# A change to a kernel

A Trainium2 kernel in Tile for eight cores. Each change is traced through the code before it is run; then its result is given, and at the end why.

## The inputs

From the reference program:

~~~python
kernel_name = 'mk_adj_preln_d2_adj_r2_608ef7'
_drawn_inputs = setup_float32
def setup_float32(seed: int=0):
    np.random.seed(seed)
    _w = jnp.asarray
    def _rec_inputs():
        import jax
        import jax.numpy as jnp
        _gk = jax.random.key(0)
        x = -0.0002928 + 1 * jax.random.normal(jax.random.fold_in(_gk, 1), (4096, 256), jnp.float32)
        _a = jax.random.bernoulli(jax.random.fold_in(_gk, 2), 0.000976562, (4096, 4096))
        _a = jnp.logical_or(_a, jnp.swapaxes(_a, -1, -2))
        _a = jnp.logical_or(_a, jnp.eye(4096, dtype=bool))
        _af = _a.astype(jnp.float32)
        adj = _af
        return (x, adj)
    x, adj = _rec_inputs()
    def _L0_gnn_setup():
        import jax, jax.numpy as jnp
        import numpy as np
        N = 4096
        D = 256
        L = 2
        NEG_SLOPE = 0.01
        def _gat_layer(x, W, adj):
            proj = x @ W
            Wh, Ws = jnp.split(proj, 2, axis=-1)
            scores = Wh @ Ws.T
            a = jax.nn.softmax(scores, axis=-1) * adj
            out = a @ Wh
            out = out + x
            return jax.nn.leaky_relu(out, NEG_SLOPE)
        key = jax.random.key(0)
        k1, k2, k3 = jax.random.split(key, 3)
        inputs = jax.random.normal(k1, (N, D), dtype=jnp.float32)
        adj = jax.random.randint(k2, (N, N), 0, 2).astype(jnp.float32)
        W_stack = jax.random.normal(k3, (L, D, 2 * D), dtype=jnp.float32) * (1.0 / np.sqrt(D))
        return {'inputs': inputs, 'adj': adj, 'W_stack': W_stack}
    _L0_gnn_all = _L0_gnn_setup()
    _L0_gnn_in = {k: v for k, v in _L0_gnn_all.items() if k in ('W_stack',)}
    del _L0_gnn_all
    def _L1_gnn_setup():
        import jax, jax.numpy as jnp
        import numpy as np
        N = 4096
        IN_C = 256
        OUT_C = 256
        key = jax.random.key(0)
        k1, k2, k3 = jax.random.split(key, 3)
        adj_matrix = jax.random.uniform(k1, (N, N), dtype=jnp.float32)
        x = jax.random.uniform(k2, (N, IN_C), dtype=jnp.float32)
        weight = jax.random.uniform(k3, (IN_C, OUT_C), dtype=jnp.float32) / 4 - 0.125
        return {'x': x, 'adj_matrix': adj_matrix, 'weight': weight}
    _L1_gnn_all = _L1_gnn_setup()
    _L1_gnn_in = {k: v for k, v in _L1_gnn_all.items() if k in ('weight',)}
    del _L1_gnn_all
    return {'x': x, 'adj': adj, 'L0_gnn_W_stack': _L0_gnn_in['W_stack'], 'L1_gnn_weight': _L1_gnn_in['weight']}
def setup_float32(seed=0):
    import zlib
    import numpy as np
    out = dict(_drawn_inputs(seed))
    spreads = {}
    factors = {'L0_gnn_W_stack': 3.848}
    for name, (base, spread) in spreads.items():
        noise = np.random.default_rng([zlib.crc32(name.encode()), seed]).standard_normal(out[name].shape)
        drawn = base * np.exp(spread * noise) if base else spread * noise
        out[name] = jnp.asarray(drawn.astype(out[name].dtype))
    for name, factor in factors.items():
        out[name] = (out[name] * factor).astype(out[name].dtype)
    return out
def setup_inputs():
    return {k: jnp.asarray(v).astype(jnp.bfloat16) for k, v in setup_float32(0).items()}
~~~

## The kernel

This version passes the check below.

~~~python
from contextlib import ExitStack
import concourse.bass as bass
import concourse.tile as tile
from concourse import mybir
BF = mybir.dt.bfloat16
HF = mybir.dt.float16
F32 = mybir.dt.float32
AF = mybir.ActivationFunctionType
ALU = mybir.AluOpType
AX = mybir.AxisListType
ET = mybir.EngineType
N, D, R, T = 4096, 256, 8, 4
P = 128
EPS = 1e-5
SLOPE = 0.01
def input_shard_spec():
    rows = (("core_a", "core_b", "hbm"), None)
    return {"x": rows, "adj": rows}
def kernel(tc, ins, outs):
    nc = tc.nc
    out = outs[0]
    with ExitStack() as es_:
        pool = lambda name, bufs: es_.enter_context(tc.sbuf_pool(name=name, bufs=bufs))
        pspool = lambda name, bufs: es_.enter_context(tc.psum_pool(name=name, bufs=bufs))
        const, keep, work, ework = pool("const", 1), pool("keep", 1), pool("work", 2), pool("ework", 3)
        adjp, small, snd_p = pool("adjp", 3), pool("small", 3), pool("snd_p", 3)
        ps_s, ps_t, ps_o = pspool("ps_s", 2), pspool("ps_t", 2), pspool("ps_o", 2)
        kv = [[keep.tile([P, R, 512], HF, name=f"kv{l}_{c}") for c in range(T)] for l in range(2)]
        gg = [keep.tile([P, R, D], HF, name=f"gg{c}") for c in range(T)]
        og = [keep.tile([P, R, D], BF, name=f"og{c}") for c in range(T)]
        cc = es_.enter_context(tc.collective(
            replica_groups=[list(range(R))], shared_outs=[a[:] for a in (*kv[0], *kv[1], *gg, *og)], sems=16,
        ))
        es_.enter_context(tc.manual_schedule(engines={ET.PE, ET.DVE, ET.Activation, ET.Pool, ET.SP}))
        nc.scalar.preload_act_table_set("natural_log_exp_and_others")
        x0 = keep.tile([P, T, D], BF, name="x0")
        nc.sync.dma_start(out=x0[:], in_=ins["x"].rearrange("(t p) d -> p t d", p=P))
        wst = [const.tile([P, 2, 512], BF, name=f"wst{l}") for l in range(2)]
        wv = ins["L0_gnn_W_stack"].rearrange("l (k p) e -> l p k e", p=P)
        nc.sync.dma_start(out=wst[0][:], in_=wv[0])
        adj = [None] * T
        def load_adj(t):
            adj[t] = adjp.tile([P, N], BF, name="adj")
            (nc.sync if t == 0 else nc.gpsimd).dma_start(out=adj[t][:], in_=ins["adj"][t * P:(t + 1) * P, :])
        load_adj(0)
        zw = const.tile([P, 512], BF, name="zw")
        nc.vector.memset(zw[:], 0.0)
        ident = const.tile([P, P], BF, name="ident")
        nc.gpsimd.memset(ident[:], 0.0)
        nc.gpsimd.affine_select(
            out=ident[:], in_=ident[:], compare_op=ALU.not_equal, fill=1.0, base=0,
            pattern=[[-1, P]], channel_multiplier=1,
        )
        identh = const.tile([P, P], HF, name="identh")
        nc.vector.tensor_copy(identh[:], ident[:])
        eps_t = const.tile([P, 1], F32, name="eps_t")
        nc.vector.memset(eps_t[:], EPS)
        warm = ps_o.tile([P, 512], F32, name="o")
        for _ in range(9):
            nc.tensor.matmul(warm[:], zw[:, 0:P], zw[:], start=True, stop=True)
        at = [[keep.tile([P, R, P], BF, name=f"at{t}_{c}") for c in range(T)] for t in range(T)]
        resid = [[keep.tile([P, D], HF, name=f"res{l}_{t}") for t in range(T)] for l in range(2)]
        xr = [keep.tile([P, D], F32, name=f"xr{t}") for t in range(T)]
        qt = [[keep.tile([P, 2, P], HF, name=f"qt{l}_{t}") for t in range(T)] for l in range(2)]
        gown = [keep.tile([P, D], HF, name=f"gown{t}") for t in range(T)]
        dinv = keep.tile([P, T], F32, name="dinv")
        ldinv = keep.tile([P, T], F32, name="ldinv")
        deg = keep.tile([P, T], F32, name="deg")
        def bcast(dst, src, sem):
            inc = cc.remote_dma_broadcast_einops(dst[:], src[:], remote_sem=cc.sems[sem], repeat="R p f -> S p R f")
            cc.wait_inc(cc.sems[sem], inc, acquire=[dst[:]])
        def proj_a(l, t):
            tp = ps_o.tile([P, 2, P], HF, name="o")
            for k in range(2):
                nc.tensor.transpose(tp[:, k, :], resid[l][t][:, k * P:(k + 1) * P], identh[:])
            hT = work.tile([P, 2, P], HF, name="hT")
            nc.scalar.activation(out=hT[:], in_=tp[:], func=AF.Copy)
            return hT
        def proj_b(l, t, hT):
            pj = ps_o.tile([P, 512], F32, name="o")
            for k in range(2):
                nc.tensor.matmul(pj[:, 0:D], hT[:, k, :], wst[l][:, k, 0:D], start=k == 0, stop=k == 1)
            for m in range(2):
                for k in range(2):
                    nc.tensor.matmul(
                        pj[:, D + m * P:D + (m + 1) * P], wst[l][:, k, D + m * P:D + (m + 1) * P], hT[:, k, :],
                        start=k == 0, stop=k == 1,
                    )
            snd = snd_p.tile([P, 512], HF, name="snd")
            nc.scalar.activation(out=snd[:], in_=pj[:], func=AF.Copy)
            bcast(kv[l][t], snd, l * T + t)
            return snd
        def proj_c(l, t, snd):
            tq = ps_o.tile([P, 2, P], HF, name="o")
            for k in range(2):
                nc.tensor.transpose(tq[:, k, :], snd[:, k * P:(k + 1) * P], identh[:])
            nc.scalar.activation(out=qt[l][t][:], in_=tq[:], func=AF.Copy)
        def adj_tr(t, c):
            tp = ps_t.tile([P, R, P], BF, name="tp")
            for r in range(R):
                o = r * 512 + c * P
                nc.tensor.transpose(tp[:, r, :], adj[t][:, o:o + P], ident[:])
            nc.scalar.activation(out=at[t][c][:], in_=tp[:], func=AF.Copy)
        mv = small.tile([P, T, 2], F32, name="mv0")
        lv = small.tile([P, T], F32, name="lv0")
        sc = small.tile([P, T], F32, name="sc0")
        for t in range(T):
            bst = small.tile([P, 6], F32, name="ln_st")
            nc.vector.bn_stats(out=bst[:], in_=x0[:, t, :])
            nc.vector.bn_aggr(out=mv[:, t, :], in_=bst[:])
        cent = [work.tile([P, D], F32, name="f32p" if t % 2 else "f32w") for t in range(T)]
        for a, b in ((0, 1), (1, T)):
            nc.scalar.activation(out=lv[:, a:b], in_=mv[:, a:b, 1], func=AF.Ln, bias=eps_t[:])
            nc.scalar.activation(out=sc[:, a:b], in_=lv[:, a:b], func=AF.Exp, scale=-0.5)
        for t in range(T):
            nc.vector.tensor_scalar(
                out=cent[t][:], in0=x0[:, t, :], scalar1=mv[:, t, 0:1], scalar2=0.0, op0=ALU.subtract, op1=ALU.max
            )
            nc.vector.tensor_scalar(out=resid[0][t][:], in0=cent[t][:], scalar1=sc[:, t:t + 1], scalar2=None, op0=ALU.mult)
        snds = []
        hT = proj_a(0, 0)
        for t in range(T):
            nxt = proj_a(0, t + 1) if t + 1 < T else None
            snds.append(proj_b(0, t, hT))
            hT = nxt
        for t in range(T):
            proj_c(0, t, snds[t])
            adj_tr(0, t)
        nc.gpsimd.dma_start(out=wst[1][:], in_=wv[1])
        load_adj(1)
        wg = const.tile([P, 2, D], BF, name="wg")
        nc.gpsimd.dma_start(out=wg[:], in_=ins["L1_gnn_weight"].rearrange("(k p) e -> p k e", p=P))
        load_adj(2)
        def degree_ops(t):
            da = work.tile([P, D], F32, name="da")
            yield lambda: nc.gpsimd.tensor_tensor(out=da[:], in0=adj[t][:, 0:D], in1=adj[t][:, D:2 * D], op=ALU.add)
            for b in range(2, N // D):
                yield lambda b=b: nc.gpsimd.tensor_tensor(out=da[:], in0=da[:], in1=adj[t][:, b * D:(b + 1) * D], op=ALU.add)
            yield lambda: nc.vector.reduce_sum(deg[:, t:t + 1], da[:], axis=AX.X)
        st = {}
        def s_stage(l, t, c):
            s = ps_s.tile([P, 1024], F32, name="s")
            if (l, t) not in st:
                st[l, t] = dict(nm=small.tile([P, T], F32, name="nm"), ls=small.tile([P, T], F32, name="ls"), obs=[], n=0, np=0)
            d = st[l, t]
            i = d["n"]
            d["n"] += 1
            nm = d["nm"]
            hm = small.tile([P, 2], F32, name="hm")
            for h in range(2):
                for k in range(2):
                    nc.tensor.matmul(
                        s[:, h * 512:(h + 1) * 512], qt[l][t][:, k, :],
                        kv[l][c][:, h * 4:(h + 1) * 4, D + k * P:D + (k + 1) * P], start=k == 0, stop=k == 1,
                    )
                nc.vector.reduce_max(hm[:, h:h + 1], s[:, h * 512:(h + 1) * 512], axis=AX.X, negate=True)
            nc.vector.tensor_tensor(out=nm[:, i:i + 1], in0=hm[:, 0:1], in1=hm[:, 1:2], op=ALU.min)
            e = ework.tile([P, 1024], HF, name="e")
            nc.scalar.activation(out=e[:], in_=s[:], func=AF.Exp, bias=nm[:, i:i + 1], accum_out=d["ls"][:, i:i + 1])
            return e
        def t_stage(l, t, c, e):
            tp = ps_t.tile([P, R, P], HF, name="tp")
            for r in range(R):
                nc.tensor.transpose(tp[:, r, :], e[:, r * P:(r + 1) * P], identh[:])
            pt = ework.tile([P, R, P], HF, name="pt")
            nc.vector.tensor_tensor(out=pt[:], in0=tp[:], in1=at[t][c][:], op=ALU.mult)
            return pt
        def o_stage(l, t, c, pt):
            o = ps_o.tile([P, D], F32, name="o")
            for r in range(R):
                nc.tensor.matmul(o[:], pt[:, r, :], kv[l][c][:, r, 0:D], start=r == 0, stop=r == R - 1)
            obs = st[l, t]["obs"]
            if len(obs) < T - 1:
                ob = work.tile([P, D], F32, name=f"ob{len(obs)}")
                nc.scalar.activation(out=ob[:], in_=o[:], func=AF.Copy)
                obs.append(ob)
                return None
            return o
        def weights_a(l, t):
            d = st[l, t]
            d["nmin"] = small.tile([P, 1], F32, name="nmin")
            nc.vector.tensor_reduce(out=d["nmin"][:], in_=d["nm"][:], axis=AX.X, op=ALU.min)
            d["w"] = small.tile([P, T], F32, name="w")
            nc.scalar.activation(out=d["w"][:], in_=d["nm"][:], func=AF.Exp, scale=-1.0, bias=d["nmin"][:])
        def weights_b(l, t):
            d = st[l, t]
            junk = small.tile([P, T], F32, name="junk")
            lt = small.tile([P, 1], F32, name="lt")
            nc.vector.scalar_tensor_tensor(
                out=junk[:], in0=d["w"][:], scalar=1.0, in1=d["ls"][:],
                op0=ALU.mult, op1=ALU.mult, accum_out=lt[:],
            )
            rl = small.tile([P, 1], F32, name="rl")
            nc.vector.reciprocal(rl[:], lt[:])
            wl = small.tile([P, T], F32, name="wl")
            nc.vector.tensor_scalar(out=wl[:], in0=d["w"][:], scalar1=rl[:], scalar2=None, op0=ALU.mult)
            d["wl"] = wl
            d["acc"] = resid[l][t]
        def partial(l, t):
            d = st[l, t]
            for i in range(d["np"], len(d["obs"])):
                ob = d["obs"][i]
                d["np"] += 1
                na = work.tile([P, D], F32, name="f32w")
                nc.gpsimd.tensor_scalar(out=ob[:], in0=ob[:], scalar1=d["wl"][:, i:i + 1], scalar2=0.0, op0=ALU.mult, op1=ALU.add)
                nc.gpsimd.tensor_tensor(out=na[:], in0=ob[:], in1=d["acc"][:], op=ALU.add)
                d["acc"] = na
        def finish(l, t, o):
            d = st[l, t]
            pre = work.tile([P, D], F32, name="f32p")
            nc.vector.scalar_tensor_tensor(
                out=pre[:], in0=o[:], scalar=d["wl"][:, T - 1:T], in1=d["acc"][:], op0=ALU.mult, op1=ALU.add
            )
            if l == 0:
                nc.vector.scalar_tensor_tensor(out=resid[1][t][:], in0=pre[:], scalar=SLOPE, in1=pre[:], op0=ALU.mult, op1=ALU.max)
                return
            xo = work.tile([P, D], F32, name="f32p")
            nc.vector.scalar_tensor_tensor(out=xo[:], in0=pre[:], scalar=SLOPE, in1=pre[:], op0=ALU.mult, op1=ALU.max)
            nc.vector.tensor_tensor(out=xr[t][:], in0=xo[:], in1=x0[:, t, :], op=ALU.add)
            bst = small.tile([P, 6], F32, name="ln_st")
            nc.vector.bn_stats(out=bst[:], in_=xr[t][:])
            mv = small.tile([P, 2], F32, name="g_mv")
            nc.vector.bn_aggr(out=mv[:], in_=bst[:])
            lv = small.tile([P, 1], F32, name="g_lv")
            nc.scalar.activation(out=lv[:], in_=mv[:, 1:2], func=AF.Ln, bias=eps_t[:])
            sc = small.tile([P, 1], F32, name="g_sc")
            nc.scalar.activation(out=sc[:], in_=lv[:], func=AF.Exp, scale=-0.5, bias=ldinv[:, t:t + 1])
            d["g"] = (mv, sc)
        def finish_g(t):
            mv, sc = st[1, t]["g"]
            nb = small.tile([P, 1], F32, name="g_nb")
            nc.vector.scalar_tensor_tensor(out=nb[:], in0=mv[:, 0:1], scalar=-1.0, in1=sc[:], op0=ALU.mult, op1=ALU.mult)
            nc.scalar.activation(out=gown[t][:], in_=xr[t][:], func=AF.Relu, scale=sc[:], bias=nb[:])
            bcast(gg[t], gown[t], 8 + t)
        items = [(0, t, c) for t in range(T) for c in range(T)]
        items += [(1, *a) for a in ((0, 0), (0, 1), (0, 2), (1, 0), (1, 1), (0, 3), (1, 2), (1, 3))]
        items += [(1, t, c) for t in (2, 3) for c in range(T)]
        last_of = {(l, t): max(n for n, i in enumerate(items) if i[:2] == (l, t)) for l in range(2) for t in range(T)}
        zt = [None, None]
        def z_own(pr):
            z = zt[pr] = ps_s.tile([P, 2, 2, P], F32, name="s")
            for q in range(2):
                for m in range(2):
                    nc.tensor.matmul(
                        z[:, q, m, :], gown[pr * 2 + q][:, m * P:(m + 1) * P],
                        identh[:], start=q == 0 and m == 0, stop=False, skip_group_check=True,
                    )
        def z_part(t, c):
            z = zt[t // 2]
            for r in range(R):
                for m in range(2):
                    nc.tensor.matmul(
                        z[:, t % 2, m, :], gg[c][:, r, m * P:(m + 1) * P], at[t][c][:, r, :],
                        start=False, stop=False, skip_group_check=True,
                    )
        def z_fin(t):
            zb = work.tile([P, 2, P], HF, name="zb")
            nc.vector.tensor_copy(zb[:], zt[t // 2][:, t % 2])
            po = ps_o.tile([P, D], F32, name="o")
            for k in range(2):
                nc.tensor.matmul(po[:], zb[:, k, :], wg[:, k, :], start=k == 0, stop=k == 1)
            rl = work.tile([P, D], F32, name="f32w")
            nc.scalar.activation(out=rl[:], in_=po[:], func=AF.Relu, scale=dinv[:, t:t + 1])
            fo = work.tile([P, D], BF, name="fo")
            nc.vector.tensor_tensor(out=fo[:], in0=rl[:], in1=xr[t][:], op=ALU.add)
            bcast(og[t], fo, 12 + t)
            nc.sync.dma_start(out=out.rearrange("(r t p) d -> t p r d", r=R, t=T)[t], in_=og[t][:])
        dq = [op for t in range(T) for op in degree_ops(t)]
        NI = len(items)
        es, pts = {}, {}
        pend_a, pend_b, pend_c, pend_g = [], [], [], []
        es[0] = s_stage(*items[0])
        for n in range(NI + 2):
            prev = n - 2
            lt_prev = items[prev][:2] if prev >= 0 and last_of[items[prev][:2]] == prev else None
            lt_cur = items[n][:2] if n < NI and last_of[items[n][:2]] == n else None
            if n == 6:
                load_adj(3)
            if lt_cur:
                weights_a(*lt_cur)
            if n + 1 < NI:
                es[n + 1] = s_stage(*items[n + 1])
            if pend_a:
                l_, t_ = pend_a.pop(0)
                pend_b.append((l_, t_, proj_a(l_, t_)))
            elif pend_c:
                proj_c(*pend_c.pop(0))
            if pend_g:
                finish_g(pend_g.pop(0))
            if lt_cur:
                weights_b(*lt_cur)
            if prev >= 0:
                o = o_stage(*items[prev], pts.pop(prev))
                if lt_cur:
                    partial(*lt_cur)
                if items[n - 1:n] and last_of[items[n - 1][:2]] == n - 1:
                    partial(*items[n - 1][:2])
                if o is not None:
                    finish(*lt_prev, o)
                    if lt_prev[0] == 0:
                        pend_a.append((1, lt_prev[1]))
                    else:
                        pend_g.append(lt_prev[1])
            if n < NI:
                pts[n] = t_stage(*items[n], es.pop(n))
            if pend_b:
                l_, t_, hT_ = pend_b.pop(0)
                pend_c.append((l_, t_, proj_b(l_, t_, hT_)))
            if 4 <= n + 2 < 16:
                adj_tr(*items[n + 2][1:])
            for _ in range(5):
                if dq and n >= 1:
                    dq.pop(0)()
            if n == 18:
                d1 = small.tile([P, T], F32, name="d1")
                nc.scalar.activation(out=d1[:], in_=deg[:], func=AF.Ln, bias=1.0)
                nc.scalar.activation(out=dinv[:], in_=d1[:], func=AF.Exp, scale=-0.5)
                nc.vector.tensor_scalar(out=ldinv[:], in0=d1[:], scalar1=-0.5, scalar2=None, op0=ALU.mult)
        finish_g(pend_g.pop(0))
        z_own(0)
        for t in range(2):
            for c in range(3):
                z_part(t, c)
        z_part(0, 3)
        z_own(1)
        z_part(1, 3)
        z_fin(0)
        z_part(2, 0)
        z_fin(1)
        for c in range(1, 4):
            z_part(2, c)
        z_part(3, 0)
        z_fin(2)
        for c in range(1, 4):
            z_part(3, c)
        z_fin(3)
~~~

## The check

Each version is built for the chip and then run in the instruction-level simulator with its race detector on. The run must end, and the outputs must be finite and agree with the reference within bounds. A version can fail by a data race, a semaphore race, a deadlock, NaN or inf, wrong values, a read of memory that it has not written, or a refusal by the build. The simulator fills memory that was never written with NaN and refuses most reads of bytes that still belong to an earlier tile. Tile gives a tile its slot at its first write; tiles of one tag take their slots in the order in which the code first writes them, while other ready work may be reordered; a deadlock over slots is found when the kernel is built.

## Change 1, to the kernel above

~~~diff
--- before.py
+++ after.py
@@ -23,13 +23,13 @@
         pool = lambda name, bufs: es_.enter_context(tc.sbuf_pool(name=name, bufs=bufs))
         pspool = lambda name, bufs: es_.enter_context(tc.psum_pool(name=name, bufs=bufs))
         const, keep, work, ework = pool("const", 1), pool("keep", 1), pool("work", 2), pool("ework", 3)
-        adjp, small, snd_p = pool("adjp", 3), pool("small", 3), pool("snd_p", 3)
-        ps_s, ps_t, ps_o = pspool("ps_s", 2), pspool("ps_t", 2), pspool("ps_o", 2)
+        adjp, small, snd_p, hTp = pool("adjp", 3), pool("small", 3), pool("snd_p", 4), pool("hTp", 4)
+        ps_s, ps_t, ps_o = pspool("ps_s", 4), pspool("ps_t", 2), pspool("ps_o", 2)
         kv = [[keep.tile([P, R, 512], HF, name=f"kv{l}_{c}") for c in range(T)] for l in range(2)]
         gg = [keep.tile([P, R, D], HF, name=f"gg{c}") for c in range(T)]
-        og = [keep.tile([P, R, D], BF, name=f"og{c}") for c in range(T)]
+        og = [kv[0][c][:, 0:4, :].rearrange("p a (b f) -> p (a b) f", b=2).bitcast(BF) for c in range(T)]
         cc = es_.enter_context(tc.collective(
-            replica_groups=[list(range(R))], shared_outs=[a[:] for a in (*kv[0], *kv[1], *gg, *og)], sems=16,
+            replica_groups=[list(range(R))], shared_outs=[a[:] for a in (*kv[0], *kv[1], *gg)], sems=16,
         ))
         es_.enter_context(tc.manual_schedule(engines={ET.PE, ET.DVE, ET.Activation, ET.Pool, ET.SP}))
         nc.scalar.preload_act_table_set("natural_log_exp_and_others")
@@ -41,8 +41,9 @@
         adj = [None] * T
         def load_adj(t):
             adj[t] = adjp.tile([P, N], BF, name="adj")
-            (nc.sync if t == 0 else nc.gpsimd).dma_start(out=adj[t][:], in_=ins["adj"][t * P:(t + 1) * P, :])
+            nc.sync.dma_start(out=adj[t][:], in_=ins["adj"][t * P:(t + 1) * P, :])
         load_adj(0)
+        load_adj(1)
         zw = const.tile([P, 512], BF, name="zw")
         nc.vector.memset(zw[:], 0.0)
         ident = const.tile([P, P], BF, name="ident")
@@ -66,15 +67,20 @@
         dinv = keep.tile([P, T], F32, name="dinv")
         ldinv = keep.tile([P, T], F32, name="ldinv")
         deg = keep.tile([P, T], F32, name="deg")
+        degh = keep.tile([P, T, 2], F32, name="degh")
         def bcast(dst, src, sem):
-            inc = cc.remote_dma_broadcast_einops(dst[:], src[:], remote_sem=cc.sems[sem], repeat="R p f -> S p R f")
-            cc.wait_inc(cc.sems[sem], inc, acquire=[dst[:]])
-        def proj_a(l, t):
-            tp = ps_o.tile([P, 2, P], HF, name="o")
+            dst = dst if isinstance(dst, bass.AP) else dst[:]
+            inc = cc.remote_dma_broadcast_einops(dst, src[:], remote_sem=cc.sems[sem], repeat="R p f -> S p R f")
+            cc.wait_inc(cc.sems[sem], inc, acquire=[dst])
+        def proj_a(l, t, early=False):
+            tp = ps_s.tile([P, 2, P], HF, name="s") if early else ps_o.tile([P, 2, P], HF, name="o")
             for k in range(2):
                 nc.tensor.transpose(tp[:, k, :], resid[l][t][:, k * P:(k + 1) * P], identh[:])
-            hT = work.tile([P, 2, P], HF, name="hT")
-            nc.scalar.activation(out=hT[:], in_=tp[:], func=AF.Copy)
+            hT = hTp.tile([P, 2, P], HF, name="hT")
+            if early:
+                nc.vector.tensor_copy(hT[:], tp[:])
+            else:
+                nc.scalar.activation(out=hT[:], in_=tp[:], func=AF.Copy)
             return hT
         def proj_b(l, t, hT):
             pj = ps_o.tile([P, 512], F32, name="o")
@@ -95,12 +101,15 @@
             for k in range(2):
                 nc.tensor.transpose(tq[:, k, :], snd[:, k * P:(k + 1) * P], identh[:])
             nc.scalar.activation(out=qt[l][t][:], in_=tq[:], func=AF.Copy)
-        def adj_tr(t, c):
+        def adj_tr(t, c, dve=False):
             tp = ps_t.tile([P, R, P], BF, name="tp")
             for r in range(R):
                 o = r * 512 + c * P
                 nc.tensor.transpose(tp[:, r, :], adj[t][:, o:o + P], ident[:])
-            nc.scalar.activation(out=at[t][c][:], in_=tp[:], func=AF.Copy)
+            if dve:
+                nc.vector.tensor_copy(at[t][c][:], tp[:])
+            else:
+                nc.scalar.activation(out=at[t][c][:], in_=tp[:], func=AF.Copy)
         mv = small.tile([P, T, 2], F32, name="mv0")
         lv = small.tile([P, T], F32, name="lv0")
         sc = small.tile([P, T], F32, name="sc0")
@@ -117,31 +126,31 @@
                 out=cent[t][:], in0=x0[:, t, :], scalar1=mv[:, t, 0:1], scalar2=0.0, op0=ALU.subtract, op1=ALU.max
             )
             nc.vector.tensor_scalar(out=resid[0][t][:], in0=cent[t][:], scalar1=sc[:, t:t + 1], scalar2=None, op0=ALU.mult)
-        snds = []
-        hT = proj_a(0, 0)
-        for t in range(T):
-            nxt = proj_a(0, t + 1) if t + 1 < T else None
-            snds.append(proj_b(0, t, hT))
-            hT = nxt
+        hTs = [proj_a(0, t, True) for t in range(T)]
+        snds = [proj_b(0, t, hTs[t]) for t in range(T)]
+        nc.sync.dma_start(out=wst[1][:], in_=wv[1])
+        wg = const.tile([P, 2, D], BF, name="wg")
+        nc.sync.dma_start(out=wg[:], in_=ins["L1_gnn_weight"].rearrange("(k p) e -> p k e", p=P))
         for t in range(T):
             proj_c(0, t, snds[t])
-            adj_tr(0, t)
-        nc.gpsimd.dma_start(out=wst[1][:], in_=wv[1])
-        load_adj(1)
-        wg = const.tile([P, 2, D], BF, name="wg")
-        nc.gpsimd.dma_start(out=wg[:], in_=ins["L1_gnn_weight"].rearrange("(k p) e -> p k e", p=P))
-        load_adj(2)
+            adj_tr(0, t, t % 2 == 1)
+        da = [keep.tile([P, D], F32, name=f"da{t}") for t in range(2, T)]
+        def degree_dve(t, h):
+            junk = const.tile([P, 2048], BF, name="djunk")
+            nc.vector.tensor_scalar(
+                out=junk[:], in0=adj[t][:, h * 2048:(h + 1) * 2048], scalar1=1.0, scalar2=0.0,
+                op0=ALU.mult, op1=ALU.add, accum_out=degh[:, t, h:h + 1],
+            )
         def degree_ops(t):
-            da = work.tile([P, D], F32, name="da")
-            yield lambda: nc.gpsimd.tensor_tensor(out=da[:], in0=adj[t][:, 0:D], in1=adj[t][:, D:2 * D], op=ALU.add)
+            a = da[t - 2]
+            yield lambda: nc.gpsimd.tensor_tensor(out=a[:], in0=adj[t][:, 0:D], in1=adj[t][:, D:2 * D], op=ALU.add)
             for b in range(2, N // D):
-                yield lambda b=b: nc.gpsimd.tensor_tensor(out=da[:], in0=da[:], in1=adj[t][:, b * D:(b + 1) * D], op=ALU.add)
-            yield lambda: nc.vector.reduce_sum(deg[:, t:t + 1], da[:], axis=AX.X)
+                yield lambda b=b: nc.gpsimd.tensor_tensor(out=a[:], in0=a[:], in1=adj[t][:, b * D:(b + 1) * D], op=ALU.add)
         st = {}
         def s_stage(l, t, c):
-            s = ps_s.tile([P, 1024], F32, name="s")
+            s = [ps_s.tile([P, 512], F32, name="s") for _ in range(2)]
             if (l, t) not in st:
-                st[l, t] = dict(nm=small.tile([P, T], F32, name="nm"), ls=small.tile([P, T], F32, name="ls"), obs=[], n=0, np=0)
+                st[l, t] = dict(nm=small.tile([P, T], F32, name="nm"), ls=small.tile([P, 2 * T], F32, name="ls"), obs=[], n=0)
             d = st[l, t]
             i = d["n"]
             d["n"] += 1
@@ -150,18 +159,21 @@
             for h in range(2):
                 for k in range(2):
                     nc.tensor.matmul(
-                        s[:, h * 512:(h + 1) * 512], qt[l][t][:, k, :],
+                        s[h][:], qt[l][t][:, k, :],
                         kv[l][c][:, h * 4:(h + 1) * 4, D + k * P:D + (k + 1) * P], start=k == 0, stop=k == 1,
                     )
-                nc.vector.reduce_max(hm[:, h:h + 1], s[:, h * 512:(h + 1) * 512], axis=AX.X, negate=True)
+                nc.vector.reduce_max(hm[:, h:h + 1], s[h][:], axis=AX.X, negate=True)
             nc.vector.tensor_tensor(out=nm[:, i:i + 1], in0=hm[:, 0:1], in1=hm[:, 1:2], op=ALU.min)
-            e = ework.tile([P, 1024], HF, name="e")
-            nc.scalar.activation(out=e[:], in_=s[:], func=AF.Exp, bias=nm[:, i:i + 1], accum_out=d["ls"][:, i:i + 1])
+            e = [ework.tile([P, 512], HF, name=f"e{h}") for h in range(2)]
+            for h in range(2):
+                nc.scalar.activation(
+                    out=e[h][:], in_=s[h][:], func=AF.Exp, bias=nm[:, i:i + 1], accum_out=d["ls"][:, h * T + i:h * T + i + 1]
+                )
             return e
         def t_stage(l, t, c, e):
             tp = ps_t.tile([P, R, P], HF, name="tp")
             for r in range(R):
-                nc.tensor.transpose(tp[:, r, :], e[:, r * P:(r + 1) * P], identh[:])
+                nc.tensor.transpose(tp[:, r, :], e[r // 4][:, (r % 4) * P:(r % 4 + 1) * P], identh[:])
             pt = ework.tile([P, R, P], HF, name="pt")
             nc.vector.tensor_tensor(out=pt[:], in0=tp[:], in1=at[t][c][:], op=ALU.mult)
             return pt
@@ -180,31 +192,30 @@
             d = st[l, t]
             d["nmin"] = small.tile([P, 1], F32, name="nmin")
             nc.vector.tensor_reduce(out=d["nmin"][:], in_=d["nm"][:], axis=AX.X, op=ALU.min)
-            d["w"] = small.tile([P, T], F32, name="w")
-            nc.scalar.activation(out=d["w"][:], in_=d["nm"][:], func=AF.Exp, scale=-1.0, bias=d["nmin"][:])
+            d["w"] = small.tile([P, 2, T], F32, name="w")
+            for h in range(2):
+                nc.scalar.activation(out=d["w"][:, h, :], in_=d["nm"][:], func=AF.Exp, scale=-1.0, bias=d["nmin"][:])
         def weights_b(l, t):
             d = st[l, t]
-            junk = small.tile([P, T], F32, name="junk")
+            junk = small.tile([P, 2 * T], F32, name="junk")
             lt = small.tile([P, 1], F32, name="lt")
             nc.vector.scalar_tensor_tensor(
-                out=junk[:], in0=d["w"][:], scalar=1.0, in1=d["ls"][:],
+                out=junk[:], in0=d["w"][:].rearrange("p h c -> p (h c)"), scalar=1.0, in1=d["ls"][:],
                 op0=ALU.mult, op1=ALU.mult, accum_out=lt[:],
             )
             rl = small.tile([P, 1], F32, name="rl")
             nc.vector.reciprocal(rl[:], lt[:])
             wl = small.tile([P, T], F32, name="wl")
-            nc.vector.tensor_scalar(out=wl[:], in0=d["w"][:], scalar1=rl[:], scalar2=None, op0=ALU.mult)
+            nc.vector.tensor_scalar(out=wl[:], in0=d["w"][:, 0, :], scalar1=rl[:], scalar2=None, op0=ALU.mult)
             d["wl"] = wl
             d["acc"] = resid[l][t]
-        def partial(l, t):
-            d = st[l, t]
-            for i in range(d["np"], len(d["obs"])):
-                ob = d["obs"][i]
-                d["np"] += 1
-                na = work.tile([P, D], F32, name="f32w")
-                nc.gpsimd.tensor_scalar(out=ob[:], in0=ob[:], scalar1=d["wl"][:, i:i + 1], scalar2=0.0, op0=ALU.mult, op1=ALU.add)
-                nc.gpsimd.tensor_tensor(out=na[:], in0=ob[:], in1=d["acc"][:], op=ALU.add)
-                d["acc"] = na
+        def partial(l, t, i):
+            d = st[l, t]
+            na = work.tile([P, D], F32, name="f32w")
+            nc.vector.scalar_tensor_tensor(
+                out=na[:], in0=d["obs"][i][:], scalar=d["wl"][:, i:i + 1], in1=d["acc"][:], op0=ALU.mult, op1=ALU.add
+            )
+            d["acc"] = na
         def finish(l, t, o):
             d = st[l, t]
             pre = work.tile([P, D], F32, name="f32p")
@@ -264,18 +275,26 @@
             fo = work.tile([P, D], BF, name="fo")
             nc.vector.tensor_tensor(out=fo[:], in0=rl[:], in1=xr[t][:], op=ALU.add)
             bcast(og[t], fo, 12 + t)
-            nc.sync.dma_start(out=out.rearrange("(r t p) d -> t p r d", r=R, t=T)[t], in_=og[t][:])
-        dq = [op for t in range(T) for op in degree_ops(t)]
+            nc.sync.dma_start(out=out.rearrange("(r t p) d -> t p r d", r=R, t=T)[t], in_=og[t])
+        dq = [op for t in range(2, T) for op in degree_ops(t)]
+        aq = [(t, c) for t in range(2, T) for c in range(T)]
         NI = len(items)
         es, pts = {}, {}
         pend_a, pend_b, pend_c, pend_g = [], [], [], []
+        degree_dve(0, 0)
+        degree_dve(0, 1)
         es[0] = s_stage(*items[0])
+        for c in range(T):
+            adj_tr(1, c, c % 2 == 1)
+        degree_dve(1, 0)
+        degree_dve(1, 1)
+        load_adj(2)
+        load_adj(3)
         for n in range(NI + 2):
             prev = n - 2
             lt_prev = items[prev][:2] if prev >= 0 and last_of[items[prev][:2]] == prev else None
+            lt_mid = items[n - 1][:2] if 1 <= n <= NI and last_of[items[n - 1][:2]] == n - 1 else None
             lt_cur = items[n][:2] if n < NI and last_of[items[n][:2]] == n else None
-            if n == 6:
-                load_adj(3)
             if lt_cur:
                 weights_a(*lt_cur)
             if n + 1 < NI:
@@ -289,13 +308,13 @@
                 finish_g(pend_g.pop(0))
             if lt_cur:
                 weights_b(*lt_cur)
+                partial(*lt_cur, 0)
+            if lt_mid:
+                partial(*lt_mid, 1)
             if prev >= 0:
                 o = o_stage(*items[prev], pts.pop(prev))
-                if lt_cur:
-                    partial(*lt_cur)
-                if items[n - 1:n] and last_of[items[n - 1][:2]] == n - 1:
-                    partial(*items[n - 1][:2])
                 if o is not None:
+                    partial(*lt_prev, 2)
                     finish(*lt_prev, o)
                     if lt_prev[0] == 0:
                         pend_a.append((1, lt_prev[1]))
@@ -306,12 +325,16 @@
             if pend_b:
                 l_, t_, hT_ = pend_b.pop(0)
                 pend_c.append((l_, t_, proj_b(l_, t_, hT_)))
-            if 4 <= n + 2 < 16:
-                adj_tr(*items[n + 2][1:])
-            for _ in range(5):
-                if dq and n >= 1:
+            if n >= 4 and aq:
+                adj_tr(*aq.pop(0))
+            for _ in range(2):
+                if dq and n >= 4:
                     dq.pop(0)()
-            if n == 18:
+            if n == 21:
+                for t in range(2):
+                    nc.vector.reduce_sum(deg[:, t:t + 1], degh[:, t, :], axis=AX.X)
+                for t in range(2, T):
+                    nc.vector.reduce_sum(deg[:, t:t + 1], da[t - 2][:], axis=AX.X)
                 d1 = small.tile([P, T], F32, name="d1")
                 nc.scalar.activation(out=d1[:], in_=deg[:], func=AF.Ln, bias=1.0)
                 nc.scalar.activation(out=dinv[:], in_=d1[:], func=AF.Exp, scale=-0.5)
~~~

### Trace

1. The diff, hunk by hunk.
 - Pools: `snd_p` goes 3→4, `hTp` is new with 4, `ps_s` goes 2→4 bufs. `og` becomes a bf16 view of `kv[0][c][:, 0:4, :]` and leaves `shared_outs`.
 - `load_adj` moves wholly to `nc.sync`, and adj 1 is loaded early.
 - `degh` is added; `bcast` takes an AP; `proj_a` gets an early form in tag "s" with a DVE copy.
 - `adj_tr` gets a DVE copy option.
 - The prologue runs four early projections; `wst[1]` and `wg` move to SP; `da` moves to keep; `degree_dve` uses const tag "djunk".
 - `s_stage`: two one-bank tiles and two `e` tiles; `ls` has 8 columns.
 - `weights_a/b`: `w` is [P,2,T].
 - `partial(l, t, i)`: one DVE op per call, tag "f32w" in `work` (2 bufs).
 - Output DMA from `og[t]`; new `dq`, `aq`.
 - Main loop: `partial` 0, 1, 2 at `lt_cur`, `lt_mid`, `lt_prev`; adj transposes and degree at new trips.

2. PSUM. Tag "s" is at most [P,512] F32 = 2 KiB, one bank, so 4 banks. "tp" is 8·128·2 = 2 KiB, 2 banks; "o" is 2 banks. The total is 8, the count the Trainium skill gives for PSUM per partition. The `z` tile is 2·2·128·4 = 2 KiB and still fits. Closed.

3. SBUF. `og` frees 4·4 KiB = 16 KiB. Added are `da` in keep at 2 KiB (the work copies freed 2 KiB), `djunk` 4 KiB, `snd` 1 KiB, and `hT` 2 KiB against 1 KiB before. `e0`+`e1` equal the old `e`. The total shrinks.

4. The `og` alias. The view `p a (b f) -> p (a b) f` with b=2 turns [P,4,512] into [P,8,256], the shape that `"S p R f"` and the output DMA need. Can a peer write it while this core still reads `kv[0]`? A core sends `og[0]` after `z_part(0, 3)`, which reads `gg[3]` from all eight cores. Each core sends `gg[3]` from `finish_g` for (1,3), and that depends on the final layer 1 matmuls, which come after every layer 0 matmul on PE. The Trainium skill states that MATMULs complete in program order. The waits on `cc.sems[8 + t]` therefore order the last `kv[0]` reads before the new writes. Semaphores 12 to 15 remain separate from 0 to 3. Closed, as far as the printed lines reach.

5. Adjacency slots. `adjp` has 3: adj 0, 1 and 2 take them, and adj 3 needs adj 0 released. Readers of adj 0 are `adj_tr(0, t, ...)` and the two `degree_dve(0, h)`, all written before `load_adj(3)`. SP does not hold anything those readers need first. Closed.

6. Who writes `at` before use? `at[0][*]` comes from the prologue and `at[1][*]` from the loop before n=0. `aq` has 8 entries popped at n=4..11: `at[2][0..3]` at n=4..7, read by `t_stage` at n=8..11; `at[3][0..3]` at n=8..11, read at n=12..15. All are in time.

7. Degree. `dq` has 2·(1+14) = 30 ops, two per trip from n=4, so it ends at n=18, before the sums at n=21. `degh` is read only for t<2, both halves written. `accum_out` is F32. `ldinv` is written at the end of n=21; its first reader is `finish(1, 0)` at n=23. Closed.

8. Softmax sums. `ls` column h·T+i holds half h of chunk i; `w` flattened by `"p h c -> p (h c)"` has the same order. Both halves share `nm[:, i:i+1]`, so the weights agree. `weights_b` runs at the last item, whose scores were issued one trip earlier. Closed.

9. Early `proj_a`. Four tiles of tag "s" and four `hT` tiles are live, with four slots in each. The DVE copy reads one PSUM input and writes SBUF. `snds` holds four tiles with `snd_p` at 4. Closed.

10. Can the "f32w" chain run with two slots? Each `partial` makes `na = work.tile([P, D], F32, name="f32w")` and reads `d["acc"]`, the previous `na`. One chain needs two at a time: the one read and the one written. The last items of the (l,t) pairs are n = 3, 7, 11, 15, then, from the interleaved list at 16..23, (0,3) at 21 and (1,3) at 23, then 27 and 31.
 First chain, (0,0): partial 0 at n=3, 1 at n=4, 2 at n=5, then `finish` at n=5. The first partial reads `resid` as `acc`. The second takes the other slot and releases the first after its read, so the third fits. The next chain starts at n=7, with no overlap.

11. The middle case: call (1,0) A and (1,1) B. A's last item is 21, B's is 23.
 - n=21: `partial(*lt_cur, 0)` writes A0 in one slot.
 - n=22: `partial(*lt_mid, 1)` writes A1 in the other, reading A0; A0 is then released.
 - n=23: `lt_cur` is B, `lt_prev` is A. The code first runs `partial(*lt_cur, 0)`, writing B0 into A0's slot. `lt_mid` is none, as item 22 is (1,2), which is not last. Then comes `partial(*lt_prev, 2)`, writing A2 with `in1=d["acc"][:]` = A1.
 A2 needs a slot. One holds B0, whose last reader is `partial(*lt_mid, 1)` for B at n=24. The other holds A1, whose last reader is the A2 instruction itself.

12. Could anything free a slot sooner? A1 cannot be released before A2 reads it, and A2 cannot be placed before a release. B0 is released by B1's write, but B1 is of the same tag and written later in code, so its first write follows A2's. All four are also `nc.vector` ops in order under `manual_schedule`. The other "f32w" tiles, `cent` and `rl`, have ended or come later. No schedule breaks the cycle.

13. Does the old order share this? There A had all three partials done at n=21, since its `obs` was complete by n=20. At n=23 B's two partials run on Pool and need the slot of A's final sum, which `finish` reads on DVE. `finish` writes "f32p" and needs no "f32w" slot, so DVE frees it. The old code closes; spreading partials over n, n+1 and n+2 makes the new overlap.

14. `ob0`..`ob2` with 2 bufs: A and B take one each per tag. `nm`, `ls` and `wl` have 3 slots with at most two chains live. No further cycle there.

15. Weighing: the `og` alias is the riskiest access for a race and is closed by the `gg` waits. The "f32w" cycle at n=23 is certain on every schedule: three tiles must be live in a tag with two slots. A slot deadlock is found when the kernel is built, before any simulated value matters. The forecast is a deadlock.

Verdict before the run: it deadlocks (chance of passing: 4 in 100).

### Result

The version deadlocked.

~~~text
concourse.bass_interp.DeadlockException: Deadlock detected!
Tile f32w_1588 (needed by I-1589, InstTensorScalarPtr from kernel.py::215) is waiting for a slot of tag 'f32w' (without tag= or offset=, a tile's tag is its name) of pool 'work' (bufs=2); all of that tag's slots are held by f32w_1525, f32w_1577.
If the tiles on a line above must be live at the same time, raise bufs= for their tag or give some of them another tag.
Core 0, ins I-1591, InstTensorScalarPtr from kernel.py::222 deadlocked waiting for instruction I-1589, InstTensorScalarPtr from kernel.py::215 to complete in instruction I-1591
Core 0, ins I-1593, InstTensorScalarPtr from kernel.py::229 deadlocked waiting for instruction I-1591, InstTensorScalarPtr from kernel.py::222 to complete in instruction I-1593
Core 0, ins I-1594, InstTensorTensor from kernel.py::230 deadlocked waiting for instruction I-1593, InstTensorScalarPtr from kernel.py::229 to complete in instruction I-1594
Core 0, ins I-1596, InstBNStats from kernel.py::232 deadlocked waiting for instruction I-1594, InstTensorTensor from kernel.py::230 to complete in instruction I-1596
Core 0, ins I-1598, InstBNStatsAggregate from kernel.py::234 deadlocked waiting for instruction I-1596, InstBNStats from kernel.py::232 to complete in instruction I-1598
Core 0, ins I-1600, InstActivation from kernel.py::236 deadlocked waiting for instruction I-1598, InstBNStatsAggregate from kernel.py::234 to complete in instruction I-1600
Core 0, ins I-1602, InstActivation from kernel.py::238 deadlocked waiting for instruction I-1600, InstActivation from kernel.py::236 to complete in instruction I-1602
Core 0, ins I-1613, InstTensorTensor from kernel.py::178 deadlocked waiting for instruction I-1598, InstBNStatsAggregate from kernel.py::234 to start in instruction I-1613
Core 0, ins I-1619, InstTensorReduce from kernel.py::165 deadlocked waiting for instruction I-1613, InstTensorTensor from kernel.py::178 to start in instruction I-1619
[cut]
~~~

## Trying a fix

Steps 11 and 12 found this: `f32w_1588` is A2, written by kernel.py::215, while `f32w_1525` and `f32w_1577` hold both slots as A1 and B0. `finish` at ::222 waits behind I-1589. A repair must supply a third slot; `ework` has three per tag.

~~~diff
--- before.py
+++ after.py
@@ -212,5 +212,5 @@
         def partial(l, t, i):
             d = st[l, t]
-            na = work.tile([P, D], F32, name="f32w")
+            na = ework.tile([P, D], F32, name="na")
             nc.vector.scalar_tensor_tensor(
                 out=na[:], in0=d["obs"][i][:], scalar=d["wl"][:, i:i + 1], in1=d["acc"][:], op0=ALU.mult, op1=ALU.add
~~~

With three slots A0, A1 and B0 fit; A2 takes A0's slot, then B1 takes A1's, and B2 that of B0 or A2. `cent` and `rl` keep the two slots of `f32w`. The new tag adds 3 KiB per partition, less than the 16 KiB that the `og` alias frees net of step 3's additions. The remaining risk is a fault the deadlock hid, above all a race on the `og` view of `kv[0]`. Chance of passing: 85 in 100.

The patched version passed the check.

The run confirms the cure; the patched version was not run on a chip. It gives up nothing of the change but 3 KiB per partition. "A repair must supply a third slot" is false: writing A2 before B0 in the trip n=23 is another mend. The forecast's "16 KiB that the `og` alias frees net of step 3's additions" is wrong: 16 KiB is the gross figure, about 10 KiB the net.

## Why change 1 failed

The rule that decides comes from the check's text: tiles of one tag are first written in code order, so a later tile cannot go first to free a slot for an earlier one. Before the change, (1,0) had written all its partial sums at n=21. Its final sum was then freed by `finish` on DVE, which needed no slot of the tag, while the second sum of (1,1) waited for that slot on Pool; its first sum took the slot that the second sum of (1,0) had left.

On a chip. The build stops while the instructions are being ordered, so no program exists and nothing reaches a chip.

The trace in hindsight. The forecast was right. Step 11 decided it, by finding the first sum of (1,1) between the second and third of (1,0); step 12 showed that neither holder can be freed first. Step 13 is right that the old order closes, but of the two sums of (1,1) at n=23 only the second needs the slot of the final sum of (1,0). Step 4 closed the `og` alias only as far as the printed lines reach; the patched version keeps that alias, so its pass settles the doubt for the check.

To carry over. When a running sum is spread over several loop trips, list which sums of neighbouring chains are live at the trips where one chain ends as another starts, in code order, and compare the count with the tag's bufs, above all where interleaved items bring two chain ends two trips apart.
